# A change to a kernel

A Trainium2 kernel in Tile. Each change is traced through the code before it is run; then its result is given, and at the end why.

## The inputs

From the reference program:

~~~python
kernel_name = 'mk_gnn_resnorm_d1_gnn_r8_b42399'
_drawn_inputs = setup_inputs
def setup_inputs(seed: int=0):
    np.random.seed(seed)
    _w = jnp.asarray
    def _rec_inputs():
        import jax
        import jax.numpy as jnp
        _gk = jax.random.key(seed)
        x = -0.000202 + 1 * jax.random.normal(jax.random.fold_in(_gk, 1), (12500, 128), jnp.float32)
        _s = jax.random.randint(jax.random.fold_in(_gk, 2), (200000,), 0, 12500, jnp.int32)
        _d = jax.random.randint(jax.random.fold_in(_gk, 3), (200000,), 0, 12500, jnp.int32)
        _loop = jnp.arange(12500, dtype=jnp.int32)
        src = jnp.concatenate([_s, _d, _loop])
        dst = jnp.concatenate([_d, _s, _loop])
        _o = jnp.argsort(dst, stable=True)
        src = src[_o]
        dst = dst[_o]
        return (x, src, dst)
    x, src, dst = _rec_inputs()
    def _L0_gnn_setup():
        import jax, jax.numpy as jnp
        import numpy as np
        N_NODES = 6250
        N_EDGES = 100000
        IN_FEAT = 128
        OUT_FEAT = 128
        key = jax.random.key(seed)
        ks = jax.random.split(key, 9)
        s = 1.0 / np.sqrt(IN_FEAT)
        return {'x': jax.random.normal(ks[0], (N_NODES, IN_FEAT), dtype=jnp.float32), 'src': jax.random.randint(ks[1], (N_EDGES,), 0, N_NODES), 'dst': jax.random.randint(ks[2], (N_EDGES,), 0, N_NODES), 'W1': jax.random.uniform(ks[3], (IN_FEAT, OUT_FEAT), jnp.float32, -s, s), 'b1': jax.random.uniform(ks[4], (OUT_FEAT,), jnp.float32, -s, s), 'W2': jax.random.uniform(ks[5], (OUT_FEAT, 1), jnp.float32, -s, s), 'b2': jax.random.uniform(ks[6], (1,), jnp.float32, -s, s), 'W4': jax.random.uniform(ks[7], (IN_FEAT, OUT_FEAT), jnp.float32, -s, s), 'b4': jax.random.uniform(ks[8], (OUT_FEAT,), jnp.float32, -s, s)}
    _L0_gnn_all = _L0_gnn_setup()
    _L0_gnn_in = {k: v for k, v in _L0_gnn_all.items() if k in ('W1', 'b1', 'W2', 'b2', 'W4', 'b4')}
    del _L0_gnn_all
    return {'x': x, 'src': src, 'dst': dst, 'L0_gnn_W1': _L0_gnn_in['W1'], 'L0_gnn_b1': _L0_gnn_in['b1'], 'L0_gnn_W2': _L0_gnn_in['W2'], 'L0_gnn_b2': _L0_gnn_in['b2'], 'L0_gnn_W4': _L0_gnn_in['W4'], 'L0_gnn_b4': _L0_gnn_in['b4']}
def setup_inputs(seed=0):
    import zlib
    import numpy as np
    out = dict(_drawn_inputs(seed))
    spreads = {}
    factors = {'L0_gnn_b1': 26.638}
    for name, (base, spread) in spreads.items():
        noise = np.random.default_rng([zlib.crc32(name.encode()), seed]).standard_normal(out[name].shape)
        drawn = base * np.exp(spread * noise) if base else spread * noise
        out[name] = jnp.asarray(drawn.astype(out[name].dtype))
    for name, factor in factors.items():
        out[name] = (out[name] * factor).astype(out[name].dtype)
    return out
~~~

## The kernel

This version passes the check below. Parts that the changes do not touch are left out, as marked.

~~~python
from contextlib import ExitStack, contextmanager
import concourse.bass as bass
import concourse.tile as tile
from concourse import mybir
from concourse.bass import IndirectOffsetOnAxis, ds
from concourse.masks import make_identity
from concourse._compat import with_exitstack
# ... lines 8 to 13 stand in the diff
SP = mybir.EngineType.SP
P = 128
D = 128
K = 8
BE = K * P
SUB = 2
WB = 96
SW = 41
AW = 130
G = 4
TC = 8
TG = 7
NZ = 10
AHEAD = 4
# ... lines 28 to 33 stand in the diff
    ctx: ExitStack,
    tc: tile.TileContext,
    x: bass.AP,
    src: bass.AP,
    dst: bass.AP,
    W1: bass.AP,
    b1: bass.AP,
    W2: bass.AP,
    b2: bass.AP,
    W4: bass.AP,
    b4: bass.AP,
    out: bass.AP,
):
# ... lines 47 to 58 stand in the diff
        t = max(1, (N - n0) // P)
        p_ = min(P, (N - n0) // t)
        chunks.append((n0, p_, t))
        n0 += p_ * t
# ... lines 63 to 100 stand in the diff
    for name, v in (("b1_r", b1), ("w2_r", W2), ("b4_r", b4)):
        rows[name] = const.tile([P, D], F32, name=name)
        nc.sync.dma_start(
            rows[name], bass.AP(tensor=v.tensor, offset=v.offset, ap=[[0, P], [1, D]]))
    b4_r, b1_r, w2_r = rows["b4_r"], rows["b1_r"], rows["w2_r"]
# ... lines 106 to 111 stand in the diff
                   allow_small_or_imprecise_dtypes=True)
    iota_p = const.tile([P, 1], F32, name="iota_p")
    nc.gpsimd.iota(iota_p, pattern=[[0, 1]], base=0, channel_multiplier=1,
                   allow_small_or_imprecise_dtypes=True)
    lag = const.tile([P, P], F32, name="lag")
    nc.gpsimd.iota(lag, pattern=[[-1, P]], base=0, channel_multiplier=1,
                   allow_small_or_imprecise_dtypes=True)
    wneg = const.tile([P, D], F32, name="wneg")
    eps_c = const.tile([P, 1], F32, name="eps_c")
    nc.vector.memset(eps_c, EPS)
    ones_r = const.tile([1, P], F32, name="ones_r")
    nc.vector.memset(ones_r, 1.0)
# ... lines 124 to 136 stand in the diff
            return c
        ge = [at_least(f"ge{i}", i * SW) for i in range(4)]
        eb = [at_least(f"eb{i}", 3 * SW + i) for i in range(1, 4)]
        m12 = const.tile([P, 1], F32, name="m12")
        nc.vector.tensor_sub(m12, ge[3], ge[1])
        m2 = const.tile([P, 1], F32, name="m2")
        nc.vector.tensor_sub(m2, ge[3], ge[2])
        one_c = const.tile([P, 1], F32, name="one_c")
        nc.vector.tensor_sub(one_c, ge[3], eb[2])
        place_c = const.tile([P, 1], F32, name="place_c")
        nc.vector.tensor_add(place_c, ge[1], ge[2])
        nc.vector.tensor_scalar(place_c, place_c, -float(SW), None, op0=OP.mult)
        nc.vector.tensor_add(place_c, place_c, iota_p)
        nc.vector.scalar_tensor_tensor(place_c, ge[3], -4.0 * N, place_c, op0=OP.mult, op1=OP.add)
        yb_buf = [const.tile([P, D], F32, name=f"yb{i}") for i in range(2)]
        bh = const.tile([P, D], BF16, name="bh")
        b1_s = const.tile([P, D], F32, name="b1_s")
        e_c = const.tile([P, 1], F32, name="e_c")
        nc.vector.memset(b1_s, 0.0)
        for i in range(3):
            nc.vector.tensor_copy(bh, b1_r)
            nc.vector.tensor_scalar(e_c, iota_p, float(WB + i), None, op0=OP.is_equal)
            nc.vector.scalar_tensor_tensor(b1_s, bh, e_c, b1_s, op0=OP.mult, op1=OP.add)
# ... lines 160 to 162 left out
        behind = const.tile([P, P], F32, name="behind")
        nc.vector.memset(behind, -4.0)
        for i in range(3):
            nc.vector.tensor_copy(behind[:WB, i * SW:(i + 1) * SW], lag[:WB, :SW])
        at = behind[WB:, 3 * SW:3 * SW + 3]
        nc.vector.tensor_scalar(at, lag[WB:, 3 * SW:3 * SW + 3], float(WB - 3 * SW), 4.25,
                                op0=OP.is_equal, op1=OP.mult)
        nc.vector.tensor_scalar(at, at, -4.0, None, op0=OP.add)
        return place_c, one_c, m12, m2, yb_buf, behind
    wx_buf = [const.tile([P, K, AW], F32, name=f"wx{i}") for i in range(3)]
    for t in wx_buf:
        nc.vector.memset(t[:, :, D + 1:], 1.0)
# ... lines 175 to 191 stand in the diff
    base_c = const.tile([P, NK, SUB], F32, name="base_c")
    base_cs = base_c.rearrange("p b h -> p (b h)")
# ... lines 194 to 200 stand in the diff
        nc.vector.tensor_scalar(base_b[:, b0:b1_], base_r[:, c0:c1:SUB], float(N - WB), None,
                                op0=OP.min)
        nc.vector.tensor_copy(base_f[:, c0:c1], base_r[:, c0:c1])
        pb = ps.tile([P, G, P], F32, name="pw").rearrange("p g d -> p (g d)")[:, :c1 - c0]
        nc.tensor.matmul(pb, ones_r, base_f[:, c0:c1], start=True, stop=True)
        first = first_c[:, c0:c1]
        nc.vector.tensor_copy(first, pb)
        for h in range(SUB):
            nc.vector.tensor_scalar(base_c[:, b0:b1_, h], first[:, ::SUB], float(N - WB), None,
                                    op0=OP.min)
        nc.vector.tensor_scalar(first, first, float(N - SW), None, op0=OP.min)
        nc.vector.tensor_sub(far[:, c0:c1], first, base_cs[:, c0:c1])
        nc.vector.memset(far[WB:, c0:c1], 0.25)
        lo = max(b0, 1)
        nc.vector.tensor_sub(step_c[:, lo:b1_], base_c[:, lo:b1_, 0], base_c[:, lo - 1:b1_ - 1, 0])
    def check_bases():
        nc.vector.tensor_copy(bad[:, 0:1], base_c[:, 0:1, 0])
        nc.vector.tensor_scalar(bad[:, 1:2], base_c[:, NK - 1:, 0], -1.0, float(N - WB),
                                op0=OP.mult, op1=OP.add)
        nc.vector.tensor_reduce(bad[:, 2:3], step_c, AX.X, OP.max)
        nc.vector.tensor_scalar(bad[:, 2:3], bad[:, 2:3], -float(WB), None, op0=OP.add)
        nc.vector.tensor_reduce(bad[:, 3:4], step_c, AX.X, OP.min)
        nc.vector.tensor_scalar(bad[:, 3:4], bad[:, 3:4], -1.0, None, op0=OP.mult)
    checked = [4]
    def check(t, width):
        c = checked[0]
        checked[0] += 2
        n = t.shape[0]
        nc.vector.tensor_reduce(bad[:n, c:c + 1], t, AX.XY, OP.max)
        nc.vector.tensor_reduce(bad[:n, c + 1:c + 2], t, AX.XY, OP.min)
        nc.vector.tensor_scalar(bad[:n, c:c + 1], bad[:n, c:c + 1], -float(width - 1), None,
# ... lines 232 to 289 stand in the diff
        name="ps_h", bufs=2, space=bass.MemoryType.PSUM
    ) as ps_h, tc.tile_pool(
        name="ps_l", bufs=1, space=bass.MemoryType.PSUM
    ) as ps_l:
        parts, blocks = {}, {}
        carry = [None]
# ... lines 296 to 298 left out
        def table_load(c):
# ... lines 300 to 302 left out
            xt = xt[:, h % 2 * BE:(h % 2 + 1) * BE].rearrange("p (t d) -> p t d", d=D)
# ... lines 304 to 306 left out
        def table_chunk(c, xt):
            n0, np_, m = chunks[c]
            zt = zbuf[NX + c % 3]
            py = ps_h.tile([P, K, D], F32, name="ph")
            for g0 in range(0, m, G):
                g = min(G, m - g0)
                px = ps_l.tile([P, G, P], F32, name="pd" if g0 else "pw")
                for j in range(g):
                    nc.tensor.transpose(px[:, j, :np_], xt[:np_, g0 + j, :], ident[:np_, :np_])
                xT = tp.tile([P, G, P], F32, name="txT")
                nc.scalar.activation(xT[:, :g, :np_], px[:, :g, :np_], AF.Copy)
                for j in range(g):
                    pe = nc.tensor.matmul(py[:np_, g0 + j, :], xT[:, j, :np_], wts[:, 0, :],
                                          start=True, stop=True)
            dve = nc.vector.tensor_copy(zt[:np_, :m, :D], py[:np_, :m, :])
            act = nc.scalar.activation(zt[:np_, :m, D:], xt[:np_, :m, :], AF.Copy)
# ... lines 323 to 326 left out
        def after(instructions):
            with ExitStack() as stack:
                for i in instructions:
                    stack.enter_context(tc.issue_after(i.ins))
                yield
        def load_block(b):
            base = nc.values_load(base_b[0:1, b:b + 1], engines=[SP], min_val=0, max_val=N - WB,
                                  skip_runtime_bounds_check_because="base_b is at most N - WB")
            xw = wp.tile([P, D], F32, name="xw", bufs=5)
            nc.sync.dma_start(xw[:WB], x[ds(base, WB), :])
            blocks[b] = {"base": base, "xw": xw}
        def window(b):
            d = blocks[b]
            pw = ps_l.tile([P, G, P], F32, name="pw")[:, 0, :]
            nc.tensor.transpose(pw[:, :WB], d["xw"][:WB], ident[:WB, :WB])
            xwT = wp.tile([P, P], F32, name="xwT", bufs=4)
            nc.scalar.activation(xwT[:, :WB], pw[:, :WB], AF.Copy)
            pw = ps_l.tile([P, G, P], F32, name="pw")[:, 0, :]
            nc.tensor.matmul(pw[:WB], xwT[:, :WB], wts[:, 0, :], start=True, stop=True)
            yb = yb_buf[b % 2]
            nc.scalar.activation(yb[:WB], pw[:WB], AF.Copy)
            ns = min(SUB, NS - b * SUB)
            py = ps_l.tile([P, G, P], F32, name="pw")[:, :ns, :]
            for h in range(ns):
                pick = wp.tile([P, P], F32, name="pick")
                nc.vector.tensor_scalar(pick[:YB], behind[:YB],
                                        far[:YB, b * SUB + h:b * SUB + h + 1], None,
                                        op0=OP.is_equal)
                nc.tensor.matmul(py[:, h, :], pick[:YB], yb[:YB], start=True, stop=True)
            yh = wp.tile([P, SUB, D], BF16, name="yh")
            nc.scalar.activation(yh[:, :ns, :], py, AF.Copy)
            nc.vector.scalar_tensor_tensor(py, yh[:, :ns, :], m12, py, op0=OP.mult, op1=OP.add)
            ym = wp.tile([P, SUB, D], BF16, name="ym")
            nc.scalar.activation(ym[:, :ns, :], py, AF.Copy)
            y3 = wp.tile([P, SUB, D], BF16, name="y3")
            nc.vector.scalar_tensor_tensor(y3[:, :ns, :], ym[:, :ns, :], m2, py,
                                           op0=OP.mult, op1=OP.add)
# ... lines 364 to 372 stand in the diff
            parts[s] = {"oh": oh}
        def spread_y(s):
            d = parts[s]
            b, h = divmod(s, SUB)
            d["ph"] = ps_h.tile([P, K, D], F32, name="ph")
            for k in range(tiles(s) if s >= NH else 0):
                nc.tensor.matmul(d["ph"][:, k, :], d["oh"][:, k, :], blocks[b]["y3"][:, h, :],
# ... lines 380 to 389 stand in the diff
            b, h = divmod(s, SUB)
            for k0 in range(0, K, G):
                px = ps_l.tile([P, G, P], F32, name="pw")
                for j in range(G):
                    nc.tensor.transpose(px[:, j, :], rows_of(s)[:, k0 + j, :], ident)
                xT = tp.tile([P, G, P], F32, name="txT")
                nc.scalar.activation(xT, px, AF.Copy)
                for j in range(G):
                    ph = d["ph"][:, k0 + j, :]
                    nc.tensor.matmul(ph, d["oh"][:, k0 + j, :], blocks[b]["y3"][:, h, :],
                                     start=True, stop=False)
                    nc.tensor.matmul(ph, xT[:, j, :], wneg, start=False, stop=True)
        def weights(s):
            n = tiles(s)
            d = parts[s]
            zs = rows_of(s)
            xs = zs if s < NH else zs[:, :, D:]
            wx = wx_buf[s % 3]
            h = wp.tile([P, K, D], F32, name="h")
# ... lines 409 to 422 stand in the diff
            for k in range(n):
                scaled = nc.scalar.activation(wx[:, k, :D], xs[:, k, :], AF.Copy,
                                              scale=wx[:, k, D:D + 1])
            return summed, scaled
        def add_up(s):
            n = tiles(s)
            d = parts.pop(s)
            b, h = divmod(s, SUB)
            bd = blocks[b]
            if h == 0:
                bd["pa"] = ps_l.tile([P, AW], F32, name="pa")
                if carry[0] is not None:
                    sh = wp.tile([P, P], F32, name="sh")
                    nc.vector.tensor_scalar(sh[:WB, :WB], lag[:WB, :WB], step_c[:WB, b:b + 1],
                                            None, op0=OP.is_equal)
                    nc.tensor.matmul(bd["pa"][:WB], sh[:WB, :WB], carry[0][:WB],
# ... lines 439 to 445 stand in the diff
                                 start=False, stop=True)
            for k in range(n):
                nc.tensor.matmul(bd["pa"][:WB], d["ow"][:, k, :], wx_buf[s % 3][:, k, :],
                                 start=h == 0 and k == 0 and carry[0] is None,
                                 stop=end and k == n - 1)
            if end:
                total(b)
        def total(b):
            d = blocks.pop(b)
# ... lines 455 to 472 stand in the diff
            nc.vector.bn_aggr(mv[:WB, i, :], st[:WB])
            of.append(d["base"])
            left = NK - 1 - b
            if len(of) == LB or (left < 12 and len(of) == 2 and left != 2) or left in (0, 1, 3):
                m = len(of)
                sd = wp.tile([P, LB], F32, name="sd")
                rooted[0] = nc.scalar.activation(
                    sd[:WB, :m], mv[:WB, :m, 1], AF.Sqrt, bias=eps_c[:WB])
                nc.vector.reciprocal(sd[:WB, :m], sd[:WB, :m])
                ready.extend((base, v[:WB, j, :], mv[:WB, j, 0:1], sd[:WB, j:j + 1])
                             for j, base in enumerate(of))
                batch.clear()
            for _ in range(min(1 if left >= 12 else 3, len(ready))):
                base, vb, mean, rstd = ready.pop(0)
                o = wp.tile([P, D], F32, name="o", bufs=4)
                nc.vector.tensor_scalar(o[:WB], vb, mean, rstd, op0=OP.subtract, op1=OP.mult)
                nc.sync.dma_start(out[ds(base, WB), :], o[:WB])
            assert left or not ready
        def fetch(b):
            if b < NK:
                load_block(b)
        xts, done = [], []
        def chunk():
# ... lines 496 to 511 stand in the diff
        while len(done) < len(chunks):
            chunk()
# ... lines 514 to 524 stand in the diff
            one_hot(0)
            spread_y(0)
# ... lines 527 to 537 stand in the diff
                fetch(s // SUB + 2)
                if s + SUB < NS:
                    window(s // SUB + 1)
            if s + 1 < NS:
                spread_y(s + 1)
            if s < NS - 1:
                one_hot_w(s)
            if s == NS - 2:
                one_hot_w(s + 1)
            if s < NS:
                weighted = weights(s)
            if s + 2 < NS:
                one_hot(s + 2)
            if s > 1:
                with after(weighted if s == NS else [rooted[0]] if s > NS else []):
                    add_up(s - 2)
    bad_i = const.tile([P, 1], I32, name="bad_i")
    with tc.tile_pool(name="post_ps", bufs=1, space=bass.MemoryType.PSUM) as pps:
        one = const.tile([P, 1], F32, name="one")
        nc.vector.tensor_reduce(one, bad, AX.X, OP.max)
        pb = pps.tile([P, P], F32, name="pb2")
        nc.tensor.transpose(pb, one.to_broadcast([P, P]), ident)
        nc.vector.tensor_reduce(one, pb, AX.X, OP.max)
# ... lines 561 to 572 stand in the diff
    groups = [(t, min(TG, NF - t), P) for t in range(0, NF, TG)]
    if N % P:
        groups.append((NF, 1, N % P))
    with tc.tile_pool(name="g_dram", bufs=1, space=bass.MemoryType.DRAM) as dram:
        z = dram.tile([NR, 2 * D], F32, name="z")
        acc = dram.tile([NR, AW], F32, name="acc")
        with tc.tile_pool(name="g_pre", bufs=1) as ep:
            ZW = 3 * AW
            zero = ep.tile([P, ZW], F32, name="zero")
            nc.vector.memset(zero, 0.0)
            acc_flat = acc.rearrange("(p r) c -> p (r c)", p=P)
            for c in range(0, NR // P * AW, ZW):
                c1 = min(c + ZW, NR // P * AW)
                nc.scalar.dma_start(acc_flat[:, c:c1], zero[:, :c1 - c])
            for r in range(N, NR, P):
                n = min(P, NR - r)
                nc.scalar.dma_start(z[r:r + n, :], zero[:n, :2 * D])
        with tc.tile_pool(name="g_tab", bufs=2) as tp, tc.tile_pool(
            name="g_tab_ps", bufs=2, space=bass.MemoryType.PSUM
        ) as tps:
            for t0, nt, n in groups:
# ... lines 594 to 600 left out
                for j in range(nt):
                    px = tps.tile([P, P], F32, name="gpx")
                    nc.tensor.transpose(px[:, :n], xs[:n, j, :], ident[:n, :n])
                    xT = tp.tile([P, P], F32, name="gxT")
                    nc.scalar.activation(xT[:, :n], px[:, :n], AF.Copy)
                    py = tps.tile([P, D], F32, name="gpy")
                    nc.tensor.matmul(py[:n], xT[:, :n], wneg, start=True, stop=True)
                    nc.scalar.activation(ny[:n, j, :], py[:n], AF.Copy)
                nc.sync.dma_start(rows[:, :, :D], ny[:n, :nt, :])
        with tc.tile_pool(name="gen1", bufs=1) as g1, tc.tile_pool(
            name="gen", bufs=2
        ) as gp, tc.tile_pool(name="gen_ps", bufs=2, space=bass.MemoryType.PSUM) as gps:
            lower = g1.tile([P, P], F32, name="lower")
            nc.vector.tensor_scalar(lower, iota_row, iota_p, None, op0=OP.is_lt)
            spare = g1.tile([P, 1], F32, name="spare")
            nc.vector.tensor_scalar(spare, iota_p, float(N), None, op0=OP.add)
            b1_r = g1.tile([P, D], F32, name="b1_r")
            w2_r = g1.tile([P, D], F32, name="w2_r")
# ... lines 619 to 633 stand in the diff
                        nc.gpsimd.indirect_dma_start(
                            out=t[:n], out_offset=None, in_=z,
                            in_offset=IndirectOffsetOnAxis(ap=i[:n, k:k + 1], axis=0))
                    h = gp.tile([P, D], F32, name="gh")
                    nc.vector.tensor_sub(h[:n], zs[:n, :D], zd[:n, :D])
                    nc.vector.tensor_add(h[:n], h[:n], b1_r[:n])
                    hs = gp.tile([P, D], F32, name="ghs")
                    lg = gp.tile([P, 1], F32, name="glg")
                    nc.vector.scalar_tensor_tensor(
                        hs[:n], h[:n], 0.0, w2_r[:n], op0=OP.max, op1=OP.mult, accum_out=lg[:n])
                    m = gp.tile([P, AW], F32, name="gm")
                    nc.scalar.activation(m[:n, D:D + 1], lg[:n], AF.Sigmoid, bias=b2_c[:n])
                    nc.vector.memset(m[:n, D + 1:], 1.0)
                    nc.vector.tensor_scalar(m[:n, :D], zs[:n, D:], m[:n, D:D + 1], None,
                                            op0=OP.mult)
                    pd = gps.tile([P, P], F32, name="gpd")
                    nc.tensor.transpose(pd[:, :n], df[:n, k:k + 1].to_broadcast([n, P]),
                                        ident[:n, :n])
                    same = gp.tile([P, P], F32, name="gsame")
                    nc.vector.tensor_scalar(same[:n, :n], pd[:n, :n], df[:n, k:k + 1], None,
                                            op0=OP.is_equal)
                    pm = gps.tile([P, AW], F32, name="gpm")
                    nc.tensor.matmul(pm[:n], same[:n, :n], m[:n], start=True, stop=True)
                    a = gp.tile([P, AW], F32, name="ga")
                    nc.scalar.activation(a[:n], pm[:n], AF.Copy)
                    e = gp.tile([P, P], F32, name="ge")
                    c = gp.tile([P, 4], F32, name="gc")
                    nc.vector.scalar_tensor_tensor(
                        e[:n, :n], same[:n, :n], 1.0, lower[:n, :n], op0=OP.mult, op1=OP.mult,
                        accum_out=c[:n, 0:1])
                    nc.vector.tensor_scalar(c[:n, 1:2], c[:n, 0:1], 0.0, None, op0=OP.is_gt)
                    nc.vector.tensor_sub(c[:n, 2:3], spare[:n], df[:n, k:k + 1])
                    nc.vector.tensor_mul(c[:n, 3:4], c[:n, 1:2], c[:n, 2:3])
                    to = gp.tile([P, 1], I32, name="gto")
                    nc.vector.tensor_add(to[:n], c[:n, 3:4], df[:n, k:k + 1])
# ... lines 669 to 678 stand in the diff
            for t0, nt, n in groups:
                for j in range(nt):
                    r0 = (t0 + j) * P
                    a = fp.tile([P, AW], F32, name="fa")
                    nc.sync.dma_start(a[:n], acc[r0:r0 + n, :])
# ... lines 684 to 686 left out
                    nc.tensor.transpose(px[:, :n], xs[:n], ident[:n, :n])
                    xT = fp.tile([P, P], F32, name="fxT")
                    nc.scalar.activation(xT[:, :n], px[:, :n], AF.Copy)
                    py = fps.tile([P, D], F32, name="fpy")
                    nc.tensor.matmul(py[:n], xT[:, :n], wts[:, 1, :], start=True, stop=True)
                    u = fp.tile([P, D], F32, name="fu")
                    nc.vector.tensor_add(u[:n], py[:n], b4_r[:n])
                    sw = fp.tile([P, 1], F32, name="fsw")
                    nc.vector.tensor_scalar(sw[:n], a[:n, D:D + 1], 1.0, None, op0=OP.add)
                    v = fp.tile([P, D], F32, name="fv")
                    nc.vector.scalar_tensor_tensor(
                        v[:n], xs[:n], sw[:n], a[:n, :D], op0=OP.mult, op1=OP.subtract)
                    nc.vector.scalar_tensor_tensor(
                        v[:n], u[:n], a[:n, D + 1:], v[:n], op0=OP.mult, op1=OP.add)
# ... lines 701 to 705 left out
                    nc.scalar.activation(sd[:n], mv[:n, 1:2], AF.Sqrt, bias=eps_c[:n])
                    nc.vector.reciprocal(sd[:n], sd[:n])
                    o = fp.tile([P, D], F32, name="fo")
                    nc.vector.tensor_scalar(
                        o[:n], v[:n], mv[:n, 0:1], sd[:n], op0=OP.subtract, op1=OP.mult)
                    nc.scalar.dma_start(out[r0:r0 + n, :], o[:n])
_INS = ['x', 'src', 'dst', 'L0_gnn_W1', 'L0_gnn_b1', 'L0_gnn_W2', 'L0_gnn_b2', 'L0_gnn_W4', 'L0_gnn_b4']
def kernel(**inputs):
# ... lines 714 to 718 left out
    for name in _INS:
        a = _np.ascontiguousarray(inputs[name])
        arrays[f"in_{name}_dram"] = a
        args.append(nc.dram_tensor(f"in_{name}_dram", a.shape, mybir.dt.from_np(a.dtype), kind="ExternalInput").ap())
    shape = tuple(inputs['x'].shape)
    args.append(nc.dram_tensor("out_0_dram", shape, F32, kind="ExternalOutput").ap())
# ... lines 725 to 728 left out
~~~

## The check

Each version is built for the chip and then run in the instruction-level simulator with its race detector on. The run must end, and the outputs must be finite and agree with the reference within bounds. A version can fail by a data race, a semaphore race, a deadlock, NaN or inf, wrong values, a read of memory that it has not written, or a refusal by the build. The simulator fills memory that was never written with NaN and refuses most reads of bytes that still belong to an earlier tile. Tile gives a tile its slot at its first write; tiles of one tag take their slots in the order in which the code first writes them, while other ready work may be reordered; a deadlock over slots is found when the kernel is built.

## Change 1, to the kernel above

~~~diff
--- before.py
+++ after.py
@@ -8,6 +8,7 @@
 F32 = mybir.dt.float32
 BF16 = mybir.dt.bfloat16
 I32 = mybir.dt.int32
+U16 = mybir.dt.uint16
 AF = mybir.ActivationFunctionType
 OP = mybir.AluOpType
 AX = mybir.AxisListType
@@ -28,6 +29,10 @@
 LB = 6
 NH = 8
 FIRST = P // K
+PLAIN = 2 * FIRST
+CE = 1050
+BIG = 1 << 16
+NOT = P
 EPS = 1e-5
 @with_exitstack
 def gnn_resnorm(
@@ -47,12 +52,13 @@
     nc = tc.nc
     N = x.shape[0]
     E = src.shape[0]
-    NB = E // BE
-    TAIL = E - NB * BE
-    NS = NB + (1 if TAIL else 0)
+    E1 = PLAIN * BE
+    NS = PLAIN - (E1 - E) // CE
+    NF = PLAIN + (E - E1) // CE
+    TAIL = E - E1 - (NF - PLAIN) * CE
     NK = -(-NS // SUB)
     KT = -(-TAIL // P)
-    RT = TAIL - (KT - 1) * P
+    assert NS == NF + 1 and TAIL <= BE and SUB == 2 and N < BIG
     chunks = [(n0, P, TC) for n0 in range(0, N - P * TC + 1, P * TC)]
     n0 = len(chunks) * P * TC
     while n0 < N:
@@ -63,38 +69,52 @@
     const = ctx.enter_context(tc.tile_pool(name="const", bufs=1))
     dram = ctx.enter_context(tc.tile_pool(name="dram", bufs=1, space=bass.MemoryType.DRAM))
     z = dram.tile([N, 2 * D], F32, name="z")
-    src_i = const.tile([P, K, NS], I32, name="src_i")
-    rel = const.tile([P, K, NS], F32, name="rel")
-    off = const.tile([P, K, NS], BF16, name="off")
-    sets = [(0, FIRST), (FIRST, P - FIRST)]
-    sets += [(s0, min(P, NS - s0)) for s0 in range(P, NS, P)]
-    ep = ctx.enter_context(tc.tile_pool(name="edges", bufs=2))
-    def load(eng, edges, s0, n):
-        t = ep.tile([P, BE], I32, name="e_i")
-        full = min(s0 + n, NB) - s0
+    ep = ctx.enter_context(tc.tile_pool(name="edges", bufs=1))
+    pp = ctx.enter_context(tc.tile_pool(name="placed", bufs=2))
+    sets = [(s0, min(P, NS - s0), min(P, NF - s0)) for s0 in range(PLAIN, NS, P)]
+    placed = {0: (const.tile([P, K, PLAIN], I32, name="src0"),
+                  const.tile([P, K, PLAIN], F32, name="rel0"),
+                  const.tile([P, K, PLAIN], BF16, name="off0"))}
+    def set_of(s):
+        s0 = 0 if s < PLAIN else PLAIN + (s - PLAIN) // P * P
+        return placed[s0], s - s0
+    def load_first(edges, s0):
+        t = const.tile([P, P], I32, name="f_i")
+        nc.sync.dma_start(
+            t, edges[s0 * BE:s0 * BE + P * P].rearrange("(p e) -> p e", e=P))
+        return t
+    def load(i):
+        s0, n, full = sets[i]
+        es = ep.tile([P, CE], I32, name="es")
+        ed = ep.tile([P, CE + 1], I32, name="ed")
+        e0 = E1 + (s0 - PLAIN) * CE
         if full < n:
-            nc.vector.memset(t[:n, :], 0)
-        eng.dma_start(
-            t[:full, :], edges[s0 * BE:(s0 + full) * BE].rearrange("(s e) -> s e", e=BE))
-        if full < n:
-            eng.dma_start(
-                t[full:n, :TAIL], edges[NB * BE:E].rearrange("(s e) -> s e", s=1))
-        return t
-    def load_first(edges):
-        t = const.tile([P, P], I32, name="f_i")
-        nc.sync.dma_start(t, edges[:P * P].rearrange("(p e) -> p e", e=P))
-        return t
-    src_f = load_first(src)
+            nc.vector.memset(es[:n, :], 0)
+            nc.vector.memset(ed[:n, :], N)
+        for t, edges, m in ((es, src, CE), (ed, dst, CE + 1)):
+            nc.sync.dma_start(t[:full, :m], bass.AP(
+                tensor=edges.tensor, offset=edges.offset + e0, ap=[[CE, full], [1, m]]))
+            if full < n:
+                nc.sync.dma_start(
+                    t[full:n, :TAIL], edges[E - TAIL:E].rearrange("(s e) -> s e", s=1))
+        bb = ep.tile([P, 1], I32, name="bb")
+        with nc.allow_non_contiguous_dma(reason="each block's first dst"):
+            nc.sync.dma_start(bb[:n], bass.AP(
+                tensor=dst.tensor, offset=dst.offset + e0, ap=[[SUB * CE, n // SUB], [0, SUB], [1, 1]]))
+        return es, ed, bb
+    src_f = load_first(src, 0)
     base_r = const.tile([1, NS], I32, name="base_r")
     def load_bases(c0, c1):
+        e0, step = (c0 * BE, BE) if c0 < PLAIN else (E1, CE)
         with nc.allow_non_contiguous_dma(reason="each part's first dst"):
             nc.sync.dma_start(base_r[:, c0:c1], bass.AP(
-                tensor=dst.tensor, offset=dst.offset + c0 * BE, ap=[[0, 1], [BE, c1 - c0]]))
+                tensor=dst.tensor, offset=dst.offset + e0, ap=[[0, 1], [step, c1 - c0]]))
     load_bases(0, FIRST)
     wts = const.tile([P, 2, D], F32, name="wts")
     nc.sync.dma_start(wts[:, 0, :], W1)
-    dst_f = load_first(dst)
-    load_bases(FIRST, NS)
+    dst_f = load_first(dst, 0)
+    load_bases(FIRST, PLAIN)
+    load_bases(PLAIN, NS)
     ident = const.tile([P, P], F32, name="ident")
     make_identity(nc, ident)
     rows = {}
@@ -106,6 +126,8 @@
     b2_c = const.tile([P, 1], F32, name="b2_c")
     nc.sync.dma_start(b2_c, bass.AP(tensor=b2.tensor, offset=b2.offset, ap=[[0, P], [1, 1]]))
     nc.sync.dma_start(wts[:, 1, :], W4)
+    src_g = load_first(src, FIRST)
+    dst_g = load_first(dst, FIRST)
     ident_b = const.tile([P, P], BF16, name="ident_b")
     iota_row = const.tile([P, P], F32, name="iota_row")
     nc.gpsimd.iota(iota_row, pattern=[[1, P]], base=0, channel_multiplier=0,
@@ -124,13 +146,13 @@
     cps = ctx.enter_context(tc.tile_pool(name="ps_c", bufs=1, space=bass.MemoryType.PSUM))
     fix = cps.tile([P, 512], F32, name="fix")
     iota_f = fix[:, :WB].rearrange("p (o m) -> p o m", o=1)
-    w2_f = fix[:, P:2 * P].rearrange("p (o m) -> p o m", o=1)
+    bits = fix[:, WB:].bitcast(I32)
+    w2_f = w2_r.rearrange("p (o m) -> p o m", o=1)
     YB = WB + 3
     def constants():
         nc.vector.tensor_copy(ident_b, ident)
         nc.vector.tensor_scalar_mul(wneg, wts[:, 0, :], -1.0)
         nc.scalar.activation(fix[:, :WB], iota_row[:, :WB], AF.Copy)
-        nc.scalar.activation(fix[:, P:2 * P], w2_r, AF.Copy)
         def at_least(name, n, v=1.0):
             c = const.tile([P, 1], F32, name=name)
             nc.vector.tensor_scalar(c, iota_p, float(n), v, op0=OP.is_ge, op1=OP.mult)
@@ -175,17 +197,18 @@
     zbuf = [const.tile([P, K, 2 * D], F32, name=f"zbuf{i}") for i in range(NZ)]
     NX = NH // 2
     def tiles(s):
-        return K if s < NB else KT
+        return K if s < NF else KT
     def rows_of(s):
         if s < NH:
             t = zbuf[s // 2].rearrange("p k d -> p (k d)")[:, (s % 2) * BE:(s % 2 + 1) * BE]
             return t.rearrange("p (k d) -> p k d", d=D)
         return zbuf[(s - NH + NX) % NZ]
     def gather(s):
+        (src_i, _, _), i = set_of(s)
         for k in range(tiles(s)):
             nc.gpsimd.indirect_dma_start(
                 out=rows_of(s)[:, k, :], out_offset=None, in_=z if s >= NH else x,
-                in_offset=IndirectOffsetOnAxis(ap=src_i[:, k, s:s + 1], axis=0))
+                in_offset=IndirectOffsetOnAxis(ap=src_i[:, k, i:i + 1], axis=0))
     base_b = const.tile([1, NK], I32, name="base_b")
     base_f = const.tile([1, NS], F32, name="base_f")
     first_c = const.tile([P, NS], F32, name="first_c")
@@ -194,7 +217,7 @@
     far = const.tile([P, NS], F32, name="far")
     step_c = const.tile([P, NK], F32, name="step_c")
     nc.vector.memset(step_c[:, 0:1], 0.0)
-    bad = const.tile([P, 4 + 16 * len(sets)], F32, name="bad")
+    bad = const.tile([P, 12 + 10 * len(sets)], F32, name="bad")
     nc.vector.memset(bad, 0.0)
     def bases(c0, c1, ps):
         b0, b1_ = c0 // SUB, -(-c1 // SUB)
@@ -232,58 +255,104 @@
                                 op0=OP.add)
         nc.vector.tensor_scalar(bad[:n, c + 1:c + 2], bad[:n, c + 1:c + 2], -1.0, None,
                                 op0=OP.mult)
-    def spread(t, s0, n):
-        return t[:, s0:s0 + n].rearrange("p (o s) -> p o s", o=1).to_broadcast([P, G, n])
-    def turn(t, n, ps):
-        f = ep.tile([P, BE], F32, name="e_f", bufs=1)
-        nc.scalar.activation(f[:n, :], t[:n, :], AF.Copy)
-        for k0 in range(0, K, G):
-            pt = ps.tile([P, G, P], F32, name="pw")
-            for j in range(G):
-                k = k0 + j
-                nc.tensor.transpose(pt[:, j, :n], f[:n, k * P:(k + 1) * P], ident[:n, :n])
-            yield k0, pt[:, :, :n]
-    def place_src(i, ps, t):
-        s0, n = sets[i]
-        for k0, pt in turn(t, n, ps):
-            nc.scalar.activation(src_i[:, k0:k0 + G, s0:s0 + n], pt, AF.Copy)
-    def place_dst(i, ps, t):
-        s0, n = sets[i]
-        for k0, pt in turn(t, n, ps):
-            o = ep.tile([P, G, P], F32, name="o_f")
-            nc.vector.tensor_tensor(o[:, :, :n], pt, spread(first_c, s0, n), op=OP.subtract)
-            r = rel[:, k0:k0 + G, s0:s0 + n]
-            nc.vector.tensor_tensor(r, pt, spread(base_cs, s0, n), op=OP.subtract)
-            nc.scalar.activation(off[:, k0:k0 + G, s0:s0 + n], o[:, :, :n], AF.Copy)
-            full = min(s0 + n, NB) - s0
-            for t_, width in ((r, WB), (o[:, :, :n], SW)):
-                check(t_[:, :, :full], width)
-                if full < n:
-                    whole = min(max(KT - 1 - k0, 0), G)
-                    if whole:
-                        check(t_[:, :whole, full:], width)
-                    if k0 <= KT - 1 < k0 + G:
-                        check(t_[:RT, whole:whole + 1, full:], width)
     def first_turned(t, ps):
-        f = ep.tile([P, P], F32, name="f_f")
+        f = const.tile([P, P], F32, name="f_f")
         nc.scalar.activation(f, t, AF.Copy)
         pt = ps.tile([P, G, P], F32, name="pw")[:, 0, :]
         nc.tensor.transpose(pt, f, ident)
         return pt.rearrange("p (s k) -> p k s", k=K)
-    def place_first_src(ps):
-        return nc.scalar.activation(src_i[:, :, :FIRST], first_turned(src_f, ps), AF.Copy)
-    def place_first_dst(ps):
-        pt = first_turned(dst_f, ps)
+    def place_first_src(s0, ps, t):
+        return nc.scalar.activation(placed[0][0][:, :, s0:s0 + FIRST], first_turned(t, ps), AF.Copy)
+    def place_first_dst(s0, ps, t):
+        pt = first_turned(t, ps)
         def spread_k(t):
-            t = t[:, :FIRST].rearrange("p (o s) -> p o s", o=1)
+            t = t[:, s0:s0 + FIRST].rearrange("p (o s) -> p o s", o=1)
             return t.to_broadcast([P, K, FIRST])
-        o = ep.tile([P, K, FIRST], F32, name="f_o")
+        o = const.tile([P, K, FIRST], F32, name="f_o")
         nc.vector.tensor_tensor(o, pt, spread_k(first_c), op=OP.subtract)
-        r = rel[:, :, :FIRST]
+        r = placed[0][1][:, :, s0:s0 + FIRST]
         nc.vector.tensor_tensor(r, pt, spread_k(base_cs), op=OP.subtract)
-        nc.scalar.activation(off[:, :, :FIRST], o, AF.Copy)
+        nc.scalar.activation(placed[0][2][:, :, s0:s0 + FIRST], o, AF.Copy)
         check(r, WB)
         check(o, SW)
+    def place(i, ps, es, ed, bb):
+        s0, n, full = sets[i]
+        es, ed, bb = es[:n], ed[:n], bb[:n]
+        v = nc.vector
+        c = ep.tile([P, 6], F32, name="col")[:n]
+        d0, nxt = ed[:, 0:1], ed[:, CE:]
+        v.tensor_scalar(c[:, 0:1], d0, -float(BIG), float(NOT * BIG), op0=OP.mult, op1=OP.add)
+        v.tensor_scalar(c[:, 1:2], d0, -float(N - SW), 0.0, op0=OP.add, op1=OP.max)
+        v.tensor_scalar(c[:, 1:2], c[:, 1:2], -float(NOT), None, op0=OP.add)
+        v.tensor_scalar(c[:, 2:3], bb, float(N - WB), float(NOT), op0=OP.min, op1=OP.add)
+        v.tensor_sub(c[:, 2:3], d0, c[:, 2:3])
+        v.tensor_sub(c[:, 3:4], nxt, d0)
+        b = bad[:n, 12 + 10 * i:22 + 10 * i]
+        v.tensor_scalar(b[:, 0:1], c[:, 3:4], -float(SW - 1), None, op0=OP.add)
+        v.tensor_scalar(b[:full, 1:2], c[:full, 3:4], -1.0, float(CE - BE), op0=OP.mult, op1=OP.add)
+        v.tensor_scalar(b[:, 2:3], c[:, 2:3], -1.0, -float(NOT), op0=OP.mult, op1=OP.add)
+        v.scalar_tensor_tensor(b[:full, 3:4], c[:full, 2:3], float(NOT - WB + 1), c[:full, 3:4],
+                               op0=OP.add, op1=OP.add)
+        yield
+        t = ep.tile([P, CE], F32, name="et")[:n]
+        nc.scalar.activation(t, ed[:, :CE], AF.Identity, scale=float(BIG), bias=c[:, 0:1])
+        C = CE // 3
+        for j in range(3):
+            at = slice(j * C, (j + 1) * C)
+            step = ps.tile([P, G, P], F32, name="pw").rearrange("p g d -> p (g d)")[:n, :C]
+            v.tensor_sub(step, ed[:, j * C + 1:(j + 1) * C + 1], ed[:, at])
+            q = ep.tile([P, C], F32, name="eq")[:n]
+            v.tensor_sub(q, es[:, at], ed[:, at])
+            yield
+            v.tensor_mul(q, q, step)
+            v.scalar_tensor_tensor(t[:, at], step, 0.0, t[:, at], op0=OP.is_equal, op1=OP.mult)
+            nc.scalar.activation(step, step, AF.Square, accum_out=b[:, 4 + j:5 + j])
+            nc.scalar.activation(q, q, AF.Square, accum_out=b[:, 7 + j:8 + j])
+            yield
+        v.tensor_add(b[:, 4:5], b[:, 4:5], b[:, 5:6])
+        v.tensor_add(b[:, 4:5], b[:, 4:5], b[:, 6:7])
+        v.tensor_sub(b[:, 4:5], b[:, 4:5], c[:, 3:4])
+        v.memset(b[:, 5:7], 0.0)
+        w = ep.tile([P, CE], I32, name="ew0")[:n]
+        v.tensor_add(w, t, es)
+        yield
+        def half(w, h):
+            return w.bitcast(U16).rearrange("p (e h) -> p e h", h=2)[:, :, h]
+        for r in range(SW.bit_length()):
+            u = ep.tile([P, CE], I32, name=f"ew{1 - r % 2}")[:n]
+            m = 1 << r
+            for c0 in range(0, CE, C):
+                c2 = min(c0 + C + m, CE)
+                c1 = c2 - m
+                bit = bits[:n, :c2 - c0]
+                v.tensor_scalar(bit, w[:, c0:c2], BIG.bit_length() - 1 + r, 1,
+                                op0=OP.logical_shift_right, op1=OP.bitwise_and)
+                v.scalar_tensor_tensor(u[:, c0:c2], bit, 0.0, w[:, c0:c2],
+                                       op0=OP.is_equal, op1=OP.mult)
+                yield
+                v.copy_predicated(u[:, c0:c1], bit[:, m:m + c1 - c0], w[:, c0 + m:c1 + m])
+                yield
+            w = u
+        o = ep.tile([P, CE + 1], F32, name="ed")[:n]
+        nc.scalar.activation(o[:, :BE], half(w, 1)[:, :BE], AF.Identity, bias=c[:, 1:2])
+        t = ep.tile([P, CE], F32, name="et")[:n]
+        nc.scalar.activation(t[:, :BE], half(w, 1)[:, :BE], AF.Identity, bias=c[:, 2:3])
+        yield
+        src_i = pp.tile([P, K, P], I32, name="src_i")
+        rel = pp.tile([P, K, P], F32, name="rel")
+        off = pp.tile([P, K, P], BF16, name="off")
+        f = ep.tile([P, CE], F32, name="es")[:n]
+        nc.scalar.activation(f[:, :BE], half(w, 0)[:, :BE], AF.Copy)
+        yield
+        for e, to in ((f, src_i), (t, rel), (o, off)):
+            for k0 in range(0, K, G):
+                pt = ps.tile([P, G, P], F32, name="pw")
+                for j in range(G):
+                    nc.tensor.transpose(pt[:, j, :n], e[:, (k0 + j) * P:(k0 + j + 1) * P],
+                                        ident[:n, :n])
+                nc.scalar.activation(to[:, k0:k0 + G, :n], pt[:, :, :n], AF.Copy)
+                yield
+        placed[s0] = src_i, rel, off
     with tc.manual_schedule(engines={SP}), tc.tile_pool(name="work", bufs=2) as wp, tc.tile_pool(
         name="tab", bufs=2
     ) as tp, tc.tile_pool(
@@ -364,9 +433,10 @@
             d.update(y3=y3, xwT=xwT)
         def one_hot(s):
             n = tiles(s)
+            (_, _, off), i = set_of(s)
             pd = ps_l.tile([P, K, P], BF16, name="pd")
             for k in range(n):
-                nc.tensor.transpose(pd[:, k, :], off[:, k, s:s + 1].to_broadcast([P, P]), ident_b)
+                nc.tensor.transpose(pd[:, k, :], off[:, k, i:i + 1].to_broadcast([P, P]), ident_b)
             oh = wp.tile([P, K, P], BF16, name="oh")
             nc.vector.tensor_scalar(oh[:, :n, :], pd[:, :n, :], place_c, one_c,
                                     op0=OP.is_equal, op1=OP.max)
@@ -380,10 +450,11 @@
                                  start=True, stop=True)
         def one_hot_w(s):
             n = tiles(s)
+            (_, rel, _), i = set_of(s)
             ow = wp.tile([P, K, WB], F32, name="ow", bufs=4)
             nc.vector.tensor_tensor(
                 ow[:, :n, :], iota_f.to_broadcast([P, n, WB]),
-                rel[:, :n, s:s + 1].to_broadcast([P, n, WB]), op=OP.is_equal)
+                rel[:, :n, i:i + 1].to_broadcast([P, n, WB]), op=OP.is_equal)
             parts[s]["ow"] = ow
         def both(s):
             d = parts[s]
@@ -409,14 +480,12 @@
             if s < NH:
                 both(s)
                 nc.vector.scalar_tensor_tensor(
-                    h, d["ph"], 0.0,
-                    w2_r.rearrange("p (o m) -> p o m", o=1).to_broadcast([P, K, D]),
-                    op0=OP.max, op1=OP.mult)
+                    h, d["ph"], 0.0, w2_f.to_broadcast([P, K, D]), op0=OP.max, op1=OP.mult)
             else:
-                nc.vector.tensor_sub(h[:, :n, :], d["ph"][:, :n, :], zs[:, :n, :D])
+                ph = d["ph"][:, :n, :]
+                nc.vector.tensor_sub(ph, ph, zs[:, :n, :D])
                 nc.vector.scalar_tensor_tensor(
-                    h[:, :n, :], h[:, :n, :], 0.0, w2_f.to_broadcast([P, n, D]),
-                    op0=OP.max, op1=OP.mult)
+                    h[:, :n, :], ph, 0.0, w2_f.to_broadcast([P, n, D]), op0=OP.max, op1=OP.mult)
             lg = wp.tile([P, K], F32, name="lg")
             summed = nc.vector.tensor_reduce(lg[:, :n], h[:, :n, :], AX.X, OP.add)
             nc.scalar.activation(wx[:, :n, D], lg[:, :n], AF.Sigmoid, bias=b2_c)
@@ -439,7 +508,7 @@
                                      start=True, stop=False)
             end = h == SUB - 1 or s == NS - 1
             if end:
-                bd["pu"] = ps_l.tile([P, G, P], F32, name="pw")[:, 0, :]
+                bd["pu"], bd["own"] = (ps_l.tile([P, G, P], F32, name="pw")[:, j, :] for j in (0, 1))
                 nc.tensor.matmul(bd["pu"][:WB], ones_r[:, :WB], b4_r[0:1, :],
                                  start=True, stop=False)
                 nc.tensor.matmul(bd["pu"][:WB], bd["xwT"][:, :WB], wts[:, 1, :],
@@ -455,18 +524,19 @@
             a = wp.tile([P, AW], F32, name="a")
             nc.scalar.activation(a[:WB], d["pa"][:WB], AF.Copy)
             carry[0] = a
-            sw = wp.tile([P, 1], F32, name="sw")
-            nc.scalar.activation(sw[:WB], a[:WB, D:D + 1], AF.Copy, bias=1.0)
-            own = fix[:WB, (2 + b % 2) * P:(3 + b % 2) * P]
-            nc.scalar.activation(own, d["xw"][:WB], AF.Copy, scale=sw[:WB])
+            sw = wp.tile([P, 2], F32, name="sw")
+            nc.scalar.activation(sw[:WB], a[:WB, D:], AF.Copy, bias=1.0)
+            deg = sw[:WB, 1:] if b * SUB >= PLAIN else a[:WB, D + 1:]
+            own = d["own"]
+            nc.scalar.activation(own[:WB], d["xw"][:WB], AF.Copy, scale=sw[:WB, 0:1])
             if not batch:
                 batch.append((wp.tile([P, LB, D], F32, name="v"),
                               wp.tile([P, LB, 2], F32, name="mv"), []))
             v, mv, of = batch[0]
             i = len(of)
-            nc.vector.tensor_sub(v[:WB, i, :], own, a[:WB, :D])
+            nc.vector.tensor_sub(v[:WB, i, :], own[:WB], a[:WB, :D])
             nc.vector.scalar_tensor_tensor(
-                v[:WB, i, :], d["pu"][:WB], a[:WB, D + 1:], v[:WB, i, :],
+                v[:WB, i, :], d["pu"][:WB], deg, v[:WB, i, :],
                 op0=OP.mult, op1=OP.add)
             st = wp.tile([P, nc.vector.BN_STATS_DIM], F32, name="st")
             nc.vector.bn_stats(st[:WB], v[:WB, i, :])
@@ -496,16 +566,16 @@
             c = len(done)
             xts.extend(table_load(i) for i in range(len(xts), min(c + 3, len(chunks))))
             done.append(table_chunk(c, xts[c]))
-        placed = place_first_src(ps_l)
+        first = place_first_src(0, ps_l, src_f)
         for s in range(AHEAD):
             gather(s)
-        with after([placed]):
+        with after([first]):
             chunk()
             chunk()
         with after(done[0]):
             bases(0, FIRST, ps_l)
         with after(done[1]):
-            place_first_dst(ps_l)
+            place_first_dst(0, ps_l, dst_f)
             place_c, one_c, m12, m2, yb_buf, behind = constants()
         fetch(0)
         fetch(1)
@@ -514,11 +584,12 @@
         with after(done[7]):
             bases(FIRST, NS, ps_l)
             check_bases()
+            place_first_src(FIRST, ps_l, src_g)
+            place_first_dst(FIRST, ps_l, dst_g)
         turns = {}
-        for i in range(1, len(sets)):
-            s = max(0, sets[i][0] - 2 * P // 3 - AHEAD) if i > 1 else 0
-            turns[s] = (i, src, place_src)
-            turns[s + 3] = (i, dst, place_dst)
+        for i, (s0, _, _) in enumerate(sets):
+            turns[PLAIN // 4 if i == 0 else s0 - P + AHEAD] = i
+        steps = iter(())
         edges = {}
         with after(done[9]):
             window(0)
@@ -527,11 +598,12 @@
             one_hot(1)
         for s in range(NS + 2):
             if s in turns:
-                i, e, f = turns[s]
-                edges[s + 5] = f, i, load(nc.sync, e, *sets[i])
+                edges[s + 3] = turns[s], load(turns[s])
             if s in edges:
-                f, i, t = edges.pop(s)
-                f(i, ps_l, t)
+                i, loaded = edges.pop(s)
+                steps = place(i, ps_l, *loaded)
+            for _ in range(4 if s < PLAIN else 1):
+                next(steps, None)
             if s + AHEAD < NS:
                 gather(s + AHEAD)
             if s % SUB == 0:
@@ -561,12 +633,11 @@
         nc.vector.tensor_scalar(bad_i, one, 0.0, None, op0=OP.is_gt)
     flag = nc.values_load(bad_i[0:1, 0:1], min_val=0, max_val=1)
     with tc.If(flag > 0):
-        any_dst(tc, x, out, src_i, rel, base_cs, wneg, wts, b1, W2, b2_c, b4_r, ident,
-                iota_row, iota_p, eps_c, NB, NS, KT, RT)
-def any_dst(tc, x, out, src_i, rel, base_cs, wneg, wts, b1, W2, b2_c, b4_r, ident,
-            iota_row, iota_p, eps_c, NB, NS, KT, RT):
+        any_dst(tc, x, out, src, dst, wneg, wts, b1, W2, b2_c, b4_r, ident, iota_row, iota_p, eps_c)
+def any_dst(tc, x, out, src, dst, wneg, wts, b1, W2, b2_c, b4_r, ident, iota_row, iota_p, eps_c):
     nc = tc.nc
     N = x.shape[0]
+    E = src.shape[0]
     NT = -(-N // P)
     NF = N // P
     NR = (NT + 1) * P
@@ -619,15 +690,17 @@
             for t, v in ((b1_r, b1), (w2_r, W2)):
                 nc.sync.dma_start(
                     t, bass.AP(tensor=v.tensor, offset=v.offset, ap=[[0, P], [1, D]]))
-            def block(s, ns):
+            def block(e0, n_k, n_p):
+                n_e = n_k * n_p
+                si = gp.tile([P, K], I32, name="gsi")
+                di = gp.tile([P, K], I32, name="gdi")
+                with nc.allow_non_contiguous_dma(reason="an edge to a partition"):
+                    for t, edges in ((si, src), (di, dst)):
+                        nc.sync.dma_start(
+                            t[:n_p, :n_k], edges[ds(e0, n_e)].rearrange("(k p) -> p k", p=n_p))
                 df = gp.tile([P, K], F32, name="gdf")
-                nc.vector.tensor_scalar(df, rel[:, :, s].rearrange("p k b -> p (k b)"),
-                                        base_cs[:, s], None, op0=OP.add)
-                di = gp.tile([P, K], I32, name="gdi")
-                nc.vector.tensor_copy(di, df)
-                si = gp.tile([P, K], I32, name="gsi")
-                nc.vector.tensor_copy(si, src_i[:, :, s].rearrange("p k b -> p (k b)"))
-                for k, n in enumerate(ns):
+                nc.vector.tensor_copy(df[:n_p, :n_k], di[:n_p, :n_k])
+                for k, n in enumerate([n_p] * n_k):
                     zs = gp.tile([P, 2 * D], F32, name="gzs")
                     zd = gp.tile([P, 2 * D], F32, name="gzd")
                     for t, i in ((zs, si), (zd, di)):
@@ -669,10 +742,13 @@
                     nc.gpsimd.indirect_dma_start(
                         out=acc, out_offset=IndirectOffsetOnAxis(ap=to[:n, :1], axis=0),
                         in_=a[:n], in_offset=None, compute_op=OP.add)
-            with tc.For_i(0, NB, 1) as s:
-                block(ds(s, 1), [P] * K)
-            if NS > NB:
-                block(ds(NB, 1), [P] * (KT - 1) + [RT])
+            whole = E // BE * BE
+            with tc.For_i(0, whole, BE) as e:
+                block(e, K, P)
+            if (E - whole) // P:
+                block(whole, (E - whole) // P, P)
+            if E % P:
+                block(E - E % P, 1, E % P)
         with tc.tile_pool(name="g_fin", bufs=2) as fp, tc.tile_pool(
             name="g_fin_ps", bufs=2, space=bass.MemoryType.PSUM
         ) as fps:
~~~

### Trace

1. Hunks in order.
   - Imports and constants: `U16`, `PLAIN=32`, `CE=1050`, `BIG=65536`, `NOT=128`.
   - Part counts: `E1`, `NS`, `NF`, `TAIL`.
   - Edge staging: pools `ep` (bufs 1) and `pp` (bufs 2), `placed`, `load`; `load_first` tiles `f_i` are now called four times.
   - `fix`: columns 96..511 become int32 `bits`; `w2_f` moves to SBUF.
   - `tiles`, `gather`, and `bad` resized to 12+10*3 columns.
   - `place`, a generator using `ep` tags `es`, `ed`, `bb`, `col`, `et`, `eq`, `ew0`, `ew1`, PSUM tag `pw`, and `bits`.
   - `one_hot` and `one_hot_w` read per-set tables; in `weights` the subtraction goes in place in `ph`.
   - `add_up`/`total`: `own` leaves `fix` for a `pw` tile of `ps_l`; `deg` gains 1.
   - The driver loop steps `place`; `any_dst` reads `src` and `dst` from DRAM.

2. Counts. E = 200000*2+12500 = 412500 and E1 = 32768. (E1-E)//CE = -379732//1050 = -362, so NS = 394 and NF = 32+361 = 393. TAIL = 379732-379050 = 682, KT = 6, NK = 197. The assertion `NS == NF + 1 and TAIL <= BE` holds. The sets are (32,128,128), (160,128,128) and (288,106,105). `check` uses columns 4..11 over four calls and `place` begins at 12, so the last column is 41 of 42. Closed.

3. What is compressed? The stable sort puts each node's self-loop last in its dst run. `step` is 1 there, and `t` becomes 0 for that edge. A kept edge carries (128+d-d0)*65536 + src, at most about 168*65536+12499 = 11,022,547, below 2^24, so the fp32 arithmetic is exact. Each kept edge moves left by d-d0 through rounds m = 1..32. For kept i<j the shift difference is at most j-i-1, so no two collide. A self-loop adds w*x-w*x = 0 to `v`, and `deg` restores the count from block 16 on. The node straddling E1 has its loop in part 32 or later and is finally written by block 16. Closed.

4. Does the last row behave? `ed` is filled with N = 12500, so step at index 681 is 12500-12499 = 1. Padding has rel = N-base, at least 96, and `iota_f` stops at 95. Slots that kept nothing have upper half 0, so rel = d0-base-128 is negative. Closed.

5. `bits` space: c2-c0 is at most 350+32 = 382, against 416 columns. Writes are 4-byte. `copy_predicated` takes its mask from PSUM and its data from SBUF, one PSUM tensor input, which the Trainium skill's PSUM page permits. `iota_f` shares that bank, but after its first ACT write both users are VectorE. Closed.

6. `place` timing. It yields 1+6+1+36+1+1+6 = 52 times, so `placed[s0]` is set on the 53rd `next`. Set 0: loaded at s=8, begun at s=11 with four steps per trip, finished at s=24; `gather(32)` comes at s=28. Set 1: loaded at 36, 39 to 91, needed at 156. Set 2: loaded at 164, 167 to 219, needed at 284. Closed.

7. `step = ps.tile([P, G, P], F32, name="pw")` stays open across a `yield`, while main-loop code first writes further `pw` tiles. Does this cycle? Its remaining readers, `v.tensor_mul(q, q, step)`, the `et` product and the `Square`, need only `q`, `t` and `ed`. None needs a later `pw` tile, and other ready work may be reordered ahead, so they can free the slot. Closed.

8. `ep` slots at bufs 1. `ew0` is rewritten in round 1, after round 0 has finished reading it. `es` is retaken by `f` after `v.tensor_add(w, t, es)`; `ed` by `o` after the three `step`/`q` chunks; `et` after that same add. Each earlier tile's last reader precedes the new writer without needing it. Closed.

9. `own` in `total`. The changed line is
   `bd["pu"], bd["own"] = (ps_l.tile([P, G, P], F32, name="pw")[:, j, :] for j in (0, 1))`.
   The element expression of a generator is evaluated once per `j`, so `ps_l.tile(...)` runs twice. `pu` and `own` are columns of two different tiles, both tagged `pw`, not two columns of one tile. The pool is opened as `name="ps_l", bufs=1`, and the call has no `bufs` of its own. Does the tag really have one slot? Banks: `fix` 1, `ph` 2 per tile times 2 = 4, and `pw`, `pd`, `pa` 1 each, for 8 of 8. There is one slot and no spare bank.

10. Follow the two tiles for block 0 (parts 0 and 1; `end` is true at s=1 of `add_up`).
    - `pu` is first written by `nc.tensor.matmul(bd["pu"][:WB], ones_r[:, :WB], b4_r[0:1, :], ...)` and takes the `pw` slot.
    - `own` is first written by `nc.scalar.activation(own[:WB], d["xw"][:WB], AF.Copy, scale=sw[:WB, 0:1])`. It needs the slot, so it waits for every accessor of the `pu` tile.
    - The last accessor of `pu` is `nc.vector.scalar_tensor_tensor(v[:WB, i, :], d["pu"][:WB], deg, v[:WB, i, :], ...)`.
    - That instruction reads `v[:WB, i, :]`, written by `nc.vector.tensor_sub(v[:WB, i, :], own[:WB], a[:WB, :D])`.
    - `tensor_sub` reads `own`.

    So `own` waits for the release of `pu`, `pu` waits for the product, the product waits for the subtraction, and the subtraction waits for `own`.

11. Can reordering break this cycle? First writes under one tag keep code order, so `own` cannot take the slot before `pu`. The product cannot precede the subtraction, because it consumes its `v`. No read of `pu` can be dropped. Before the change `own` lay in `fix[:WB, (2 + b % 2) * P:(3 + b % 2) * P]`, outside the `pw` slot, so no such edge existed. The cycle holds on every schedule, at the first block.

12. A second place: `load_first` gives all four tiles the name `f_i` in `const` (bufs 1). `src_g` waits for `dst_f` to be read under `after(done[1])`, and `dst_g` waits for `src_g` to be read under `after(done[7])`. If a fixed order held the table loads behind these DMAs on the SP queue, that would be another cycle. The loads' lines are left out, so nothing is concluded.

13. The `bb` load pairs a `[n,1]` destination with a source of dims [n/2, 2, 1]. Element counts agree (106 = 53*2). Whether the builder demands equal shapes is not shown, and the Trainium skill does not say. This stays open as a smaller chance of refusal.

14. `any_dst`: 412500//1024 = 402 whole blocks cover 411648 edges. The remaining 852 give 6 full columns and 84 more. `di` and `si` are loaded before use, and `df` is copied over the same extent. Closed.

15. Weighing. The compaction, the tail and the per-set tables hold. The fault met on every schedule is the two-tile `pu`/`own` allocation on a single slot, a cycle over slots found when the kernel is built. The `f_i` reuse points the same way but rests on unseen lines. The forecast is a deadlock.

Verdict before the run: it deadlocks (chance of passing: 4 in 100).

### Result

The version deadlocked.

~~~text
DeadlockException: Deadlock detected!
Tile xw_1430 (needed by I-1431, InstDMACopy from kernel.py::405) is waiting for a slot of tag 'xw' (without tag= or offset=, a tile's tag is its name) of pool 'work' (bufs=5); all of that tag's slots are held by xw_1208, xw_395, xw_400, xw_799, xw_987.
Tile pick_1440 (needed by I-1441, InstTensorScalarPtr from kernel.py::421) is waiting for a slot of tag 'pick' (without tag= or offset=, a tile's tag is its name) of pool 'work' (bufs=2); all of that tag's slots are held by pick_1218, pick_1221.
Tile pw_1158 (needed by I-1173, InstActivation from kernel.py::531) is waiting for a slot of tag 'pw' (without tag= or offset=, a tile's tag is its name) of pool 'ps_l' (bufs=1); all of that tag's slots are held by pw_1157.
Tile oh_1286 (needed by I-1287, InstTensorScalarPtr from kernel.py::441) is waiting for a slot of tag 'oh' (without tag= or offset=, a tile's tag is its name) of pool 'work' (bufs=2); all of that tag's slots are held by oh_1065, oh_1155.
Tile pd_1370 (needed by I-1371, InstMatmult from kernel.py::439) is waiting for a slot of tag 'pd' (without tag= or offset=, a tile's tag is its name) of pool 'ps_l' (bufs=1); all of that tag's slots are held by pd_1277.
Tile ow_1698 (needed by I-1699, InstTensorTensor from kernel.py::455) is waiting for a slot of tag 'ow' (without tag= or offset=, a tile's tag is its name) of pool 'work' (bufs=4); all of that tag's slots are held by ow_1232, ow_1325, ow_1454, ow_1555.
Tile sh_2129 (needed by I-2130, InstTensorScalarPtr from kernel.py::505) is waiting for a slot of tag 'sh' (without tag= or offset=, a tile's tag is its name) of pool 'work' (bufs=2); all of that tag's slots are held by sh_1726, sh_1906.
If the tiles on a line above must be live at the same time, raise bufs= for their tag or give some of them another tag.
  line 801, in kernel: with tile.TileContext(nc) as tc:
~~~

## Trying a fix

Steps 9 to 11 found this fault. The message's third line shows it: `pw_1158`, needed by the activation I-1173, is `own`; `pw_1157`, holding the only slot of `pw` in `ps_l`, is `pu`. A repair must put both in one tile.

~~~diff
--- before.py
+++ after.py
@@ -509,5 +509,6 @@
             end = h == SUB - 1 or s == NS - 1
             if end:
-                bd["pu"], bd["own"] = (ps_l.tile([P, G, P], F32, name="pw")[:, j, :] for j in (0, 1))
+                pw = ps_l.tile([P, G, P], F32, name="pw")
+                bd["pu"], bd["own"] = pw[:, 0, :], pw[:, 1, :]
                 nc.tensor.matmul(bd["pu"][:WB], ones_r[:, :WB], b4_r[0:1, :],
                                  start=True, stop=False)
~~~

One `pw` tile now holds both columns, so writing `own` needs no second slot and the subtraction can feed the product. Both lie in one bank, where Tile orders TensorE, ScalarE and VectorE. No bank is added. No `f_i` tile appears among the waiters, which speaks against step 12's cycle. The new risk is what the deadlock hid: the compaction's values and the left-out lines. The recounted arithmetic holds, so a pass is likely. Chance of passing: 83 in 100.

The patched version passed the check.

The run confirms the one-tile repair with the whole change in place; the patched version was not run on a chip. The patch cures the fault. That a repair "must" put both in one tile is too strict: an SBUF tile for `own` would break the cycle too. The pass does not show whether `flag` left `any_dst` unused. "The message's third line" should read fourth: the exception, `xw` and `pick` lines come first.

## Why change 1 failed

The check states the deciding rule: a tile gets its slot at its first write, and first writes of one tag keep the code's order. The opening of `ps_l` with `bufs=1` makes that order binding here.

On a chip. The build stops while the instructions are being ordered, so no program exists and nothing reaches a chip.

The trace in hindsight. The verdict was right. Steps 9 to 11 decided it, and they hold.

The pass settles two doubts. The four `f_i` tiles of step 12 stand unchanged in the patched version, so their reuse makes no deadlock; that step rested on left-out lines and concluded nothing. The `bb` load of step 13 also stands there, so the builder accepts its shapes.

Recounted: NS 394, NF 393, TAIL 682, 52 yields, eight PSUM banks and 852 left-over edges.

To carry over. When a buffer moves under a tag that other tiles use, count how many times `tile()` really runs, comprehensions included. If more tiles of that tag must be live at once than it has slots, check whether the last use of a tile that holds a slot depends on a tile that waits for one; if every slot is held that way, the build deadlocks.
